# GRU kernel start-up: gate biases put in by matmul, a separate buffer for the first inputs, weight loads split over two DMA queues, and the semaphore counts that follow

A Trainium2 kernel in raw Bass, reviewed for correctness before it was run.

## The reference

~~~python
import numpy as np
import jax
import jax.numpy as jnp
def _softmax(x, axis=-1):
    return jax.nn.softmax(x, axis=axis)
def _gelu(x):
    return jax.nn.gelu(x, approximate=True)
def _silu(x):
    return jax.nn.silu(x)
def _sigmoid(x):
    return jax.nn.sigmoid(x)
def _layernorm(x, axis=-1, eps=1e-05):
    m = jnp.mean(x, axis=axis, keepdims=True)
    v = jnp.var(x, axis=axis, keepdims=True)
    return (x - m) / jnp.sqrt(v + eps)
def _scatter_add(tgt, idx, src, axis=0):
    return tgt.at[idx].add(src)
def _segment_sum(src, seg, n):
    return jax.ops.segment_sum(src, seg, n)
kernel_name = 'mk_cond_resid_d1_seqx_r2_73e926'
def setup_inputs(seed: int=0):
    np.random.seed(seed)
    _w = jnp.asarray
    def _rec_inputs():
        import jax
        import jax.numpy as jnp
        _rk = jax.random.key(seed)
        x = 0.0001044 + 1 * jax.random.normal(jax.random.fold_in(_rk, 1), (16, 512, 512), jnp.float32)
        _lenS = 512 - jax.random.randint(jax.random.fold_in(_rk, 7), (16,), 0, max(1, 512 // 4) + 1, jnp.int32)
        _lenS2 = 512 - jax.random.randint(jax.random.fold_in(_rk, 8), (16,), 0, max(1, 512 // 4) + 1, jnp.int32)
        cond_1024 = 0.00141218 + 0.997886 * jax.random.normal(jax.random.fold_in(_rk, 11), (16, 512), jnp.float32)
        return (x, cond_1024)
    x, cond_1024 = _rec_inputs()
    def _L0_cond_setup():
        import jax, jax.numpy as jnp
        import numpy as np
        B, T, C = (64, 256, 512)
        key = jax.random.key(seed)
        ks = jax.random.split(key, 17)
        s_in = 1.0 / np.sqrt(C)
        def lin(kw, kb, fan_in):
            s = 1.0 / np.sqrt(fan_in)
            W = jax.random.uniform(kw, (C, fan_in), jnp.float32, -s, s)
            b = jax.random.uniform(kb, (C,), jnp.float32, -s, s)
            return (W, b)
        Wxz, bxz = lin(ks[0], ks[1], C)
        Whz, bhz = lin(ks[2], ks[3], C)
        Wxr, bxr = lin(ks[4], ks[5], C)
        Whr, bhr = lin(ks[6], ks[7], C)
        Wxh, bxh = lin(ks[8], ks[9], C)
        Whh, bhh = lin(ks[10], ks[11], C)
        Whq, bhq = lin(ks[12], ks[13], C)
        X = jax.random.normal(ks[14], (B, T, C), jnp.float32)
        h0 = jax.random.normal(ks[15], (B, C), jnp.float32)
        return {'X': X, 'h0': h0, 'Wxz': Wxz, 'bxz': bxz, 'Whz': Whz, 'bhz': bhz, 'Wxr': Wxr, 'bxr': bxr, 'Whr': Whr, 'bhr': bhr, 'Wxh': Wxh, 'bxh': bxh, 'Whh': Whh, 'bhh': bhh, 'Whq': Whq, 'bhq': bhq}
    _L0_cond_all = _L0_cond_setup()
    _L0_cond_in = {k: v for k, v in _L0_cond_all.items() if k in ('Wxz', 'bxz', 'Whz', 'bhz', 'Wxr', 'bxr', 'Whr', 'bhr', 'Wxh', 'bxh', 'Whh', 'bhh', 'Whq', 'bhq')}
    del _L0_cond_all
    return {'x': x, 'cond_1024': cond_1024, 'L0_cond_Wxz': _L0_cond_in['Wxz'], 'L0_cond_bxz': _L0_cond_in['bxz'], 'L0_cond_Whz': _L0_cond_in['Whz'], 'L0_cond_bhz': _L0_cond_in['bhz'], 'L0_cond_Wxr': _L0_cond_in['Wxr'], 'L0_cond_bxr': _L0_cond_in['bxr'], 'L0_cond_Whr': _L0_cond_in['Whr'], 'L0_cond_bhr': _L0_cond_in['bhr'], 'L0_cond_Wxh': _L0_cond_in['Wxh'], 'L0_cond_bxh': _L0_cond_in['bxh'], 'L0_cond_Whh': _L0_cond_in['Whh'], 'L0_cond_bhh': _L0_cond_in['bhh'], 'L0_cond_Whq': _L0_cond_in['Whq'], 'L0_cond_bhq': _L0_cond_in['bhq']}
def reference(x, cond_1024, L0_cond_Wxz, L0_cond_bxz, L0_cond_Whz, L0_cond_bhz, L0_cond_Wxr, L0_cond_bxr, L0_cond_Whr, L0_cond_bhr, L0_cond_Wxh, L0_cond_bxh, L0_cond_Whh, L0_cond_bhh, L0_cond_Whq, L0_cond_bhq):
    import jax
    import jax.numpy as jnp
    def _L0_cond_ref(X, h0, Wxz, bxz, Whz, bhz, Wxr, bxr, Whr, bhr, Wxh, bxh, Whh, bhh, Whq, bhq):
        import jax, jax.numpy as jnp
        import numpy as np
        B, T, C = (64, 256, 512)
        Xz = jnp.einsum('btc,hc->tbh', X, Wxz) + bxz
        Xr = jnp.einsum('btc,hc->tbh', X, Wxr) + bxr
        Xh = jnp.einsum('btc,hc->tbh', X, Wxh) + bxh
        def step(H, xs):
            xz, xr, xh = xs
            Z = jax.nn.sigmoid(xz + H @ Whz.T + bhz)
            R = jax.nn.sigmoid(xr + H @ Whr.T + bhr)
            H_tilda = jnp.tanh(xh + R * H @ Whh.T + bhh)
            H_new = Z * H + (1.0 - Z) * H_tilda
            Y = H_new @ Whq.T + bhq
            return (H_new, Y)
        _, Ys = jax.lax.scan(step, h0, (Xz, Xr, Xh))
        return jnp.transpose(Ys, (1, 0, 2))
    x = x + _L0_cond_ref(x, cond_1024, L0_cond_Wxz, L0_cond_bxz, L0_cond_Whz, L0_cond_bhz, L0_cond_Wxr, L0_cond_bxr, L0_cond_Whr, L0_cond_bhr, L0_cond_Wxh, L0_cond_bxh, L0_cond_Whh, L0_cond_bhh, L0_cond_Whq, L0_cond_bhq)
    return x
_drawn_inputs = setup_inputs
def setup_inputs(seed=0):
    import zlib
    import numpy as np
    out = dict(_drawn_inputs(seed))
    spreads = {}
    factors = {'cond_1024': 3.353,
     'L0_cond_bxz': 22.801,
     'L0_cond_Whz': 4.098,
     'L0_cond_bhz': 24.378,
     'L0_cond_Wxr': 8.0,
     'L0_cond_bxr': 200.0,
     'L0_cond_Whr': 8.0,
     'L0_cond_bhr': 200.0,
     'L0_cond_bxh': 4.701,
     'L0_cond_bhh': 4.614}
    for name, (base, spread) in spreads.items():
        noise = np.random.default_rng([zlib.crc32(name.encode()), seed]).standard_normal(out[name].shape)
        drawn = base * np.exp(spread * noise) if base else spread * noise
        out[name] = jnp.asarray(drawn.astype(out[name].dtype))
    for name, factor in factors.items():
        out[name] = (out[name] * factor).astype(out[name].dtype)
    return out
~~~

## The kernel before

This version passed the check below.

~~~python
from contextlib import ExitStack
import concourse.bass as bass
from concourse import mybir
F32 = mybir.dt.float32
ALU = mybir.AluOpType
ACT = mybir.ActivationFunctionType
P = 128
G = 4
Q = 32
B = 16
C = G * P
R, Z, H = range(3)
PARTS = [(0, 1), (1, 2), (2, 4)]
N = len(PARTS)
def gru(nc, x_t, x_res, h0, w_x, w_h, w_q, b_gate, b_out, out):
    turns = x_t.shape[0]
    pairs = 2 * turns
    half = G // 2
    W = P + P // 2
    CW = G * W
    YW = P // 2
    with ExitStack() as ctx:
        def sb(name, shape):
            return ctx.enter_context(nc.sbuf_tensor(name, shape, F32))
        def bank(name, banks=1):
            return ctx.enter_context(nc.psum_tensor(name, [P, 512 * banks], F32))
        def sem(name):
            return ctx.enter_context(nc.semaphore(name))
        wx = [sb(f"wx_{n}", [P, G, CW]) for n in "vu"]
        wh = [sb(f"wh{g}", [P, G, C]) for g in range(3)]
        wq = sb("wq", [P, G, C])
        w_sum = [sb(f"t{n}", [P, half, CW]) for n in range(1, 5)]
        bias_in = sb("bias_in", [P, 2, 2, W])
        bias_rows = sb("bias_rows", [P, 2, W])
        bias_out = sb("bias_out", [P, P])
        xr = sb("xr", [P, 2, G, Q])
        x_b1 = sb("x_b1", [P, half, Q])
        x_sum = {n: sb(f"s{n}", [P, half, Q]) for n in range(1, 5)}
        p16 = sb("p16", [P, W])
        p167 = sb("p167", [P, W])
        wq_sum = [sb(f"yt{n}", [P, half, G * YW]) for n in range(1, 5)]
        h_sum = {n: sb(f"ys{n}", [P, half, Q]) for n in range(1, 5)}
        q16 = sb("q16", [P, YW])
        q167 = sb("q167", [P, YW])
        bias_q = sb("bias_q", [P, 3 * YW])
        y_io = sb("y_io", [P, 2, P])
        scanned = sb("scanned", [P, 2, G, 3 * B, 2])
        states = scanned[:, :, :, :, 1]
        h0_in = sb("h0_in", [P, G, B])
        zeros = sb("zeros", [P, P])
        scan_by = sb("scan_by", [P, G, B, 2])
        scan_on = sb("scan_on", [P, G, B, 2])
        z_not, cand, kept = scan_by[:, :, :, 1], scan_on[:, :, :, 0], scan_on[:, :, :, 1]
        reset_state = sb("reset_state", [P, G, 2 * B])
        pre_t = [sb(f"pre_t{g}", [P, G, Q]) for g in range(3)]
        r_gate = sb("r_gate", [P, G, B])
        z_gate = sb("z_gate", [P, G, B])
        gates = [bank(f"gates{a}", 2) for a in range(2)]
        y_bank = bank("y_bank")
        p16_bank = bank("p16_bank")
        p5_bank = bank("p5_bank")
        p7_bank = bank("p7_bank")
        zeros_ready = sem("zeros_ready")
        zeroed = sem("zeroed")
        wx_loaded = [sem("wv_loaded"), sem("wu_loaded")]
        wh_loaded = [sem(f"wh_loaded{g}") for g in range(3)]
        wq_loaded = sem("wq_loaded")
        bias_out_loaded = sem("bias_out_loaded")
        t_ready = [sem(f"t{n}_ready") for n in range(1, 5)]
        bias_loaded = sem("bias_loaded")
        bias_ready = sem("bias_ready")
        h0_loaded = sem("h0_loaded")
        h0_ready = sem("h0_ready")
        banks_primed = sem("banks_primed")
        x_filled = sem("x_filled")
        p5_filled = sem("p5_filled")
        q_filled = sem("q_filled")
        y_filled = sem("y_filled")
        xr_loaded = sem("xr_loaded")
        xr_used = sem("xr_used")
        s1_ready = sem("s1_ready")
        s2_ready = sem("s2_ready")
        s4_ready = sem("s4_ready")
        s3_ready = sem("s3_ready")
        xb_loaded = sem("xb_loaded")
        xb_used = sem("xb_used")
        p1_done = sem("p1_done")
        p56_done = sem("p56_done")
        p7_done = sem("p7_done")
        p16_copied = sem("p16_copied")
        p167_ready = sem("p167_ready")
        va_put = sem("va_put")
        ua_put = sem("ua_put")
        vb_put = sem("vb_put")
        ub_put = sem("ub_put")
        yt_ready = [sem(f"yt{n}_ready") for n in range(1, 5)]
        bias_q_ready = sem("bias_q_ready")
        ys13_ready = sem("ys13_ready")
        ys2_ready = sem("ys2_ready")
        ys4_ready = sem("ys4_ready")
        q1_done = sem("q1_done")
        q2_done = sem("q2_done")
        q6_done = sem("q6_done")
        q57_done = sem("q57_done")
        q34_done = sem("q34_done")
        q16_copied = sem("q16_copied")
        q167_ready = sem("q167_ready")
        yv_a_put = sem("yv_a_put")
        y_u_put = sem("y_u_put")
        yv_b_put = sem("yv_b_put")
        y_loaded = [sem("y_loaded0"), sem("y_loaded1")]
        y_projected = sem("y_projected")
        y_added = sem("y_added")
        stored = [sem("stored0"), sem("stored1")]
        pre_done = [sem("r_pre_done"), sem("z_pre_done"), sem("h_pre_done")]
        r_turned = [sem(f"r_turned{h}") for h in range(N)]
        z_turned = sem("z_turned")
        h_turned = [sem(f"h_turned{h}") for h in range(N)]
        r_ready = [sem(f"r_ready{h}") for h in range(N)]
        z_ready = sem("z_ready")
        cand_ready = [sem(f"cand_ready{h}") for h in range(N)]
        reset_ready = [sem(f"reset_ready{h}") for h in range(N)]
        state_ready = [sem(f"state_ready{h}") for h in range(N)]
        block = ctx.enter_context(nc.Block())
        Z_AT = 512 - P
        R_AT = (512, 512 + W)
        H_AT = 512 + P // 2
        Q16_AT, Q5_AT, Q7_AT, Y_AT = 0, YW, 2 * YW, (3 * YW, 3 * YW + P)
        def flat(t):
            return t.rearrange("p m b -> p (m b)")
        def v_cols(par):
            return gates[par][:, Z_AT:Z_AT + W]
        def u_cols(par):
            return gates[par][:, H_AT:H_AT + W]
        def gate_rows(g, par, rows):
            if g == R:
                return gates[par][rows, 512:512 + 2 * W].rearrange("p (a c) -> p a c", a=2)[:, :, 0:P // 2]
            at = Z_AT if g == Z else H_AT
            return gates[par][rows, at:at + P]
        def gate_part(g, par, a, b):
            at = R_AT[a // half] - (a // half) * (P // 2) if g == R else Z_AT if g == Z else H_AT
            return gates[par][:, at + Q * a:at + Q * b]
        def state_before(c):
            par, s = divmod(c, 2)
            return states[:, 1 - par, :, 2 * B:3 * B] if s == 0 else states[:, par, :, B:2 * B]
        def turn_loop(eng, turn):
            turn(0, first=True, last=False)
            with eng.Fori(1, turns - 1) as i:
                turn(i, first=False, last=False)
            turn(turns - 1, first=False, last=True)
        @block.sync
        def _(sp):
            def load_xr(n):
                sp.dma_start(xr[:], x_t[n]).then_inc(xr_loaded, 16)
            def load_xb(n):
                sp.dma_start(x_b1[:], x_t[n][:, 1, half:G]).then_inc(xb_loaded, 16)
            def load_res(k, par):
                sp.dma_start(y_io[:, par], x_res[k]).then_inc(y_loaded[par], 16)
            def store(k, par):
                sp.wait_ge(y_added, k + 1)
                sp.dma_start(out[k], y_io[:, par]).then_inc(stored[par], 16)
            def turn(i, reload, last):
                if not last:
                    sp.wait_ge(xr_used, i + 1)
                    sp.wait_ge(s3_ready, i)
                    load_xr(i + 1)
                if reload:
                    for par in range(2):
                        sp.wait_ge(stored[par], 16 * (i - 1))
                        load_res(2 * i - 2 + par, par)
                if not last:
                    sp.wait_ge(xb_used, i)
                    load_xb(i + 1)
                for par in range(2):
                    store(2 * i - 2 + par, par)
            load_xr(0)
            sp.dma_start(wx[0][:], w_x[0]).then_inc(wx_loaded[0], 16)
            sp.dma_start(bias_in[:], b_gate).then_inc(bias_loaded, 16)
            sp.dma_start(wx[1][:], w_x[1]).then_inc(wx_loaded[1], 16)
            sp.dma_start(h0_in[:], h0).then_inc(h0_loaded, 16)
            for g in range(3):
                sp.dma_start(wh[g][:], w_h[g]).then_inc(wh_loaded[g], 16)
            sp.wait_ge(xr_used, 1)
            load_xr(1)
            load_xb(1)
            sp.wait_ge(wh_loaded[H], 16)
            sp.dma_start(bias_out[:], b_out).then_inc(bias_out_loaded, 16)
            sp.dma_start(wq[:], w_q).then_inc(wq_loaded, 16)
            load_res(0, 0)
            load_res(1, 1)
            turn(1, reload=False, last=False)
            with sp.Fori(2, turns - 1) as i:
                turn(i, reload=True, last=False)
            turn(turns - 1, reload=True, last=True)
            for par in range(2):
                sp.wait_ge(stored[par], 16 * (turns - 1))
                load_res(pairs - 2 + par, par)
            for par in range(2):
                store(pairs - 2 + par, par)
            for par in range(2):
                sp.wait_ge(stored[par], 16 * turns)
        @block.gpsimd
        def _(pool):
            def sum_1(n):
                pool.wait_ge(xr_loaded, 16 * (n + 1))
                nc.gpsimd.tensor_tensor(x_sum[1][:], xr[:, 1, 0:half], xr[:, 1, half:G], ALU.add).then_inc(s1_ready, 1)
            def sum_2(n):
                pool.wait_ge(s1_ready, n)
                nc.gpsimd.tensor_tensor(x_sum[2][:], x_sum[1][:], xr[:, 0, 0:half], ALU.subtract).then_inc(s2_ready, 1)
            def sum_4(n):
                pool.wait_ge(s2_ready, n)
                nc.gpsimd.tensor_tensor(x_sum[4][:], xr[:, 0, half:G], x_sum[2][:], ALU.subtract).then_inc(s4_ready, 1)
            def sum_3():
                nc.gpsimd.tensor_tensor(x_sum[3][:], xr[:, 0, 0:half], xr[:, 1, 0:half], ALU.subtract
                                        ).then_inc(s3_ready, 1)
            def output_biases():
                pool.wait_ge(bias_out_loaded, 16)
                nc.gpsimd.tensor_copy(bias_q[:, 0:YW], bias_out[:, 0:YW])
                nc.gpsimd.tensor_tensor(bias_q[:, YW:2 * YW], bias_out[:, YW:P], bias_out[:, 0:YW], ALU.subtract)
                nc.gpsimd.memset(bias_q[:, 2 * YW:3 * YW], 0.0).then_inc(bias_q_ready, 1)
            def turn(i, first, last):
                if first:
                    output_biases()
                if not last:
                    pool.wait_ge(state_ready[N - 1], 4 * i + 2)
                    sum_1(i + 1)
                    pool.wait_ge(z_turned, 4 * i + 2)
                    sum_2(i + 1)
                    pool.wait_ge(z_turned, 4 * i + 3)
                    sum_3()
                    pool.wait_ge(z_turned, 4 * i + 4)
                    sum_4(i + 1)
            nc.gpsimd.memset(zeros[:], 0.0).then_inc(zeros_ready, 1)
            nc.gpsimd.memset(scanned[:], 0.0).then_inc(zeroed, 1)
            nc.gpsimd.memset(scan_by[:], 0.0).then_inc(zeroed, 1)
            nc.gpsimd.memset(reset_state[:], 0.0).then_inc(zeroed, 1)
            pool.wait_ge(zeroed, 3)
            pool.wait_ge(h0_loaded, 16)
            nc.gpsimd.tensor_copy(states[:, 1, :, 2 * B:3 * B], h0_in[:]).then_inc(h0_ready, 1)
            turn_loop(pool, turn)
        @block.tensor
        def _(pe):
            ALL, WIDE, NARROW = (0, W), (0, P), (P, W)
            def products(to, at, of, w, m, cols, start=False, stop=False):
                a, b = cols
                for j in range(G):
                    mm = nc.tensor.matmul(to[Q * j:Q * (j + 1), at + a:at + b], of[:, m, :], w[:, m, W * j + a:W * j + b],
                                          start=start, stop=stop, skip_group_check=True)
                return mm
            def y_product(at, of, w):
                for m in range(half):
                    for j in range(G):
                        mm = nc.tensor.matmul(y_bank[Q * j:Q * (j + 1), at:at + YW], of(m), w(m, j), start=False,
                                              stop=(m == half - 1), skip_group_check=True)
                return mm
            def state(par, part):
                return lambda m: states[:, par, part * half + m, B:3 * B]
            def state_sum(n):
                return lambda m: h_sum[n][:, m, :]
            def wq_part(part, col):
                return lambda m, j: wq[:, part * half + m, P * j + col:P * j + col + YW]
            def wq_of(n):
                return lambda m, j: wq_sum[n - 1][:, m, YW * j:YW * (j + 1)]
            def q1():
                y_product(Q16_AT, state(0, 0), wq_part(0, 0)).then_inc(q1_done, 1)
            def q2():
                y_product(Y_AT[0], state(0, 1), wq_part(1, 0)).then_inc(q2_done, 1)
            def q3():
                y_product(Y_AT[0] + YW, state_sum(4), wq_part(1, YW)).then_inc(q34_done, 1)
            def q4():
                y_product(Y_AT[1], state(1, 1), wq_of(4))
            def q5():
                y_product(Q5_AT, state_sum(1), wq_of(1))
            def q6():
                y_product(Q16_AT, state_sum(2), wq_of(2)).then_inc(q6_done, 1)
            def q7():
                y_product(Q7_AT, state_sum(3), wq_of(3)).then_inc(q57_done, 1)
            def project_y(par):
                to, at = ((p7_bank, 0), (y_bank, Y_AT[1]))[par]
                for m in range(G):
                    for j in range(G):
                        mm = nc.tensor.matmul(to[Q * j:Q * (j + 1), at:at + P],
                                              states[:, par, m, B:3 * B], wq[:, m, P * j:P * (j + 1)], start=False,
                                              stop=(m == G - 1), skip_group_check=True)
                return mm
            def recur(g, i, c, first=False):
                t = 4 * i + c
                par, s = divmod(c, 2)
                if first and c == 0:
                    pe.wait_ge(wh_loaded[g], 16)
                for m in range(G):
                    for h, (a, _) in enumerate(PARTS):
                        if m == a and g == R:
                            pe.wait_ge(state_ready[h], t + 1)
                        if m == a and g == H:
                            pe.wait_ge(reset_ready[h], t + 1)
                    if g == H:
                        of = reset_state[:, m, B:2 * B] if s == 0 else reset_state[:, m, :]
                    else:
                        of = state_before(c)[:, m] if s == 0 else states[:, par, m, 0:2 * B]
                    rows = B if s == 0 else 2 * B
                    for j in range(G):
                        w = wh[g][:, m, P * j:P * (j + 1)]
                        if g == R:
                            w = w.rearrange("p (a c) -> p a c", a=2)
                        mm = nc.tensor.matmul(gate_rows(g, par, slice(Q * j, Q * j + rows)), of, w, start=False,
                                              stop=(m == G - 1), skip_group_check=True)
                mm.then_inc(pre_done[g], 1)
            def p1(m, cols):
                return products(p16_bank, 0, xr[:, 0, 0:half], wx[0][:, 0:half], m, cols,
                                start=(m == 0 and cols[0] == 0), stop=(m == half - 1))
            def p6(m, cols):
                return products(p16_bank, 0, x_sum[2], w_sum[1], m, cols, stop=(m == half - 1))
            def p5(m, cols):
                return products(p5_bank, 0, x_sum[1], w_sum[0], m, cols, stop=(m == half - 1))
            def p7(m, cols):
                return products(p7_bank, 0, x_sum[3], w_sum[2], m, cols, start=(m == 0 and cols[0] == 0),
                                stop=(m == half - 1))
            def p2(m, cols):
                return products(gates[0], Z_AT, xr[:, 0, half:G], wx[0][:, half:G], m, cols)
            def p3(m):
                return products(gates[0], H_AT, x_sum[4], wx[1][:, half:G], m, ALL)
            def p4(m, cols):
                return products(gates[1], Z_AT, x_b1, w_sum[3], m, cols)
            def keep_busy(groups):
                for _ in range(groups):
                    for j in range(G):
                        nc.tensor.matmul(p7_bank[Q * j:Q * (j + 1), 0:P], zeros[:, 0:Q], zeros[:], start=True, stop=True)
            def turn(i, first, last):
                recur(R, i, 0, first)
                if first:
                    keep_busy(4)
                recur(Z, i, 0, first)
                if first:
                    keep_busy(5)
                else:
                    pe.wait_ge(yt_ready[1], 1)
                    pe.wait_ge(ys2_ready, i)
                    q6()
                recur(H, i, 0, first)
                if not first:
                    pe.wait_ge(t_ready[2], 1)
                    pe.wait_ge(s3_ready, i)
                    p7(0, ALL)
                    p7(1, ALL).then_inc(p7_done, 1)
                    pe.wait_ge(yt_ready[2], 1)
                    pe.wait_ge(q16_copied, i)
                    q5()
                    q7()
                if not last:
                    pe.wait_ge(xr_loaded, 16 * (i + 2))
                    p1(0, WIDE)
                recur(R, i, 1)
                recur(Z, i, 1)
                if not last:
                    p1(0, NARROW)
                    p1(1, NARROW)
                recur(H, i, 1)
                if not last:
                    p1(1, WIDE).then_inc(p1_done, 1)
                if not first:
                    pe.wait_ge(xb_loaded, 16 * i)
                    pe.wait_ge(t_ready[3], 1)
                    pe.wait_ge(vb_put, i)
                    for m in range(half):
                        for cols in (WIDE, NARROW):
                            mm = p4(m, cols)
                    mm.then_inc(xb_used, 1)
                if not last:
                    if first:
                        pe.wait_ge(t_ready[0], 1)
                    pe.wait_ge(s1_ready, i + 1)
                    pe.wait_ge(p5_filled, i + 1)
                    p5(0, ALL)
                    p5(1, NARROW)
                recur(R, i, 2)
                recur(Z, i, 2)
                if not first:
                    pe.wait_ge(yt_ready[3], 1)
                    if last:
                        pe.wait_ge(yv_b_put, i)
                    else:
                        pe.wait_ge(q_filled, i + 1)
                    q4()
                recur(H, i, 2)
                if not last:
                    if first:
                        pe.wait_ge(t_ready[1], 1)
                    pe.wait_ge(s2_ready, i + 1)
                    pe.wait_ge(va_put, i + 1)
                    p6(0, ALL)
                    p6(1, ALL)
                    p5(1, WIDE).then_inc(p56_done, 1)
                if not first:
                    pe.wait_ge(ys4_ready, i)
                    q3()
                if not last:
                    if first:
                        pe.wait_ge(wq_loaded, 16)
                        pe.wait_ge(q_filled, 1)
                    q1()
                recur(R, i, 3)
                recur(Z, i, 3)
                if not last:
                    p2(0, WIDE)
                recur(H, i, 3)
                if last:
                    pe.wait_ge(y_filled, 2)
                    project_y(0).then_inc(y_projected, 1)
                else:
                    pe.wait_ge(ua_put, i + 1)
                    p2(0, NARROW)
                    for cols in (WIDE, NARROW):
                        p2(1, cols)
                    pe.wait_ge(s4_ready, i + 1)
                    for m in range(half):
                        mm = p3(m)
                    mm.then_inc(xr_used, 1)
                    pe.wait_ge(yv_a_put, i + 1)
                    q2()
            pe.wait_ge(zeros_ready, 1)
            for to, at in ((gates[0], Z_AT), (gates[0], 512), (gates[1], Z_AT), (gates[1], 512), (y_bank, 0), (p5_bank, 0)):
                for j in range(G):
                    nc.tensor.matmul(to[Q * j:Q * (j + 1), at:at + P], zeros[:, 0:Q], zeros[:], start=True, stop=True)
            for to, at in ((gates[0], 512), (gates[1], 512), (p5_bank, 0), (y_bank, 0), (y_bank, P), (y_bank, 2 * P)):
                for j in range(G):
                    mm = nc.tensor.matmul(to[Q * j:Q * (j + 1), at + P:at + 2 * P], zeros[:, 0:Q], zeros[:], start=False,
                                          stop=True, skip_group_check=True)
            mm.then_inc(banks_primed, 1)
            pe.wait_ge(x_filled, 2)
            pe.wait_ge(xr_loaded, 16)
            pe.wait_ge(wx_loaded[0], 16)
            for par in range(2):
                for m in range(G):
                    for cols in (WIDE, NARROW):
                        products(gates[par], Z_AT, xr[:, par], wx[0], m, cols)
            keep_busy(6)
            pe.wait_ge(wx_loaded[1], 16)
            for par in range(2):
                for m in range(G):
                    mm = products(gates[par], H_AT, xr[:, par], wx[1], m, ALL)
            mm.then_inc(xr_used, 1)
            turn_loop(pe, turn)
            for h in range(N):
                pe.wait_ge(state_ready[h], 2 * pairs + 1)
            project_y(1).then_inc(y_projected, 1)
        @block.scalar
        def _(act):
            def fill_p5():
                nc.scalar.copy(p5_bank[:, 0:W], bias_rows[:, 1]).then_inc(p5_filled, 1)
            def fill_q():
                nc.scalar.copy(y_bank[:, 0:3 * YW], bias_q[:]).then_inc(q_filled, 1)
            def copy_q1(i):
                act.wait_ge(q1_done, i + 1)
                nc.scalar.copy(y_bank[:, Y_AT[0]:Y_AT[0] + YW], y_bank[:, Q16_AT:Q16_AT + YW]).then_inc(yv_a_put, 1)
            def copy_p16(n):
                act.wait_ge(p56_done, n)
                nc.scalar.copy(p16[:], p16_bank[:, 0:W]).then_inc(p16_copied, 1)
            def turn(i, first, last):
                for c in range(4):
                    t = 4 * i + c
                    mine = slice(B * (c % 2), B * (c % 2 + 1))
                    if c == 2:
                        if first:
                            act.wait_ge(bias_q_ready, 1)
                        else:
                            act.wait_ge(y_u_put, i)
                            nc.scalar.copy(y_bank[:, Y_AT[1]:Y_AT[1] + YW], q167[:]).then_inc(yv_b_put, 1)
                        if not last:
                            fill_q()
                    elif c == 3:
                        if not last:
                            copy_p16(i + 1)
                        if not first:
                            act.wait_ge(y_added, 2 * i)
                        if not last:
                            copy_q1(i)
                        else:
                            nc.scalar.copy(p7_bank[:, 0:P], bias_out[:]).then_inc(y_filled, 1)
                            nc.scalar.copy(y_bank[:, Y_AT[1]:Y_AT[1] + P], bias_out[:]).then_inc(y_filled, 1)
                    for h, (a, b) in enumerate(PARTS):
                        act.wait_ge(r_turned[h], t + 1)
                        nc.scalar.activation(r_gate[:, a:b], pre_t[R][:, a:b, mine], ACT.Sigmoid
                                             ).then_inc(r_ready[h], 1)
                    act.wait_ge(z_turned, t + 1)
                    nc.scalar.activation(z_not, pre_t[Z][:, :, mine], ACT.Sigmoid, scale=-1.0)
                    nc.scalar.activation(z_gate[:], pre_t[Z][:, :, mine], ACT.Sigmoid).then_inc(z_ready, 1)
                    if c == 0 and not first:
                        act.wait_ge(q6_done, i)
                        nc.scalar.copy(q16[:], y_bank[:, Q16_AT:Q16_AT + YW]).then_inc(q16_copied, 1)
                    elif c == 1 and not last:
                        if not first:
                            act.wait_ge(ub_put, i)
                        fill_p5()
                    for h, (a, b) in enumerate(PARTS):
                        act.wait_ge(h_turned[h], t + 1)
                        nc.scalar.activation(cand[:, a:b], pre_t[H][:, a:b, mine], ACT.Tanh
                                             ).then_inc(cand_ready[h], 1)
            act.wait_ge(bias_ready, 1)
            act.wait_ge(banks_primed, 1)
            for par in range(2):
                nc.scalar.copy(gates[par][:, Z_AT:Z_AT + 2 * W], bias_rows[:].rearrange("p a c -> p (a c)")
                               ).then_inc(x_filled, 1)
            turn_loop(act, turn)
        @block.vector
        def _(dve):
            def turn_pre(g, par, part, done):
                a, b = part
                nc.vector.transpose(flat(pre_t[g][:, a:b]), gate_part(g, par, a, b)).then_inc(done, 1)
            def add_y(par, loads, y):
                dve.wait_ge(y_loaded[par], 16 * loads)
                nc.vector.tensor_tensor(y_io[:, par, :], y, y_io[:, par, :], ALU.add).then_inc(y_added, 1)
            def outputs(par):
                return y_bank[:, Y_AT[par]:Y_AT[par] + P]
            def state_sums(i):
                h_a0, h_a1, h_b0, h_b1 = (states[:, par, part * half:(part + 1) * half, B:3 * B]
                                          for par in range(2) for part in range(2))
                for h in range(N):
                    dve.wait_ge(state_ready[h], 4 * i + 1)
                nc.vector.tensor_tensor(h_sum[1][:], h_b0, h_b1, ALU.add)
                nc.vector.tensor_tensor(h_sum[3][:], h_a0, h_b0, ALU.subtract).then_inc(ys13_ready, 1)
                dve.wait_ge(ys13_ready, i)
                nc.vector.tensor_tensor(h_sum[2][:], h_sum[1][:], h_a0, ALU.subtract).then_inc(ys2_ready, 1)
                dve.wait_ge(ys2_ready, i)
                nc.vector.tensor_tensor(h_sum[4][:], h_a1, h_sum[2][:], ALU.subtract).then_inc(ys4_ready, 1)
            def put_y(i):
                q5, q7 = (y_bank[:, at:at + YW] for at in (Q5_AT, Q7_AT))
                dve.wait_ge(q16_copied, i)
                dve.wait_ge(q57_done, i)
                nc.vector.tensor_tensor(q167[:], q16[:], q7, ALU.add).then_inc(q167_ready, 1)
                nc.vector.tensor_tensor(y_bank[:, Y_AT[0] + YW:Y_AT[0] + P], q16[:], q5, ALU.add)
                dve.wait_ge(q167_ready, i)
                nc.vector.tensor_tensor(y_bank[:, Y_AT[1] + YW:Y_AT[1] + P], q167[:], q5, ALU.add).then_inc(y_u_put, 1)
            def put_va(n):
                dve.wait_ge(p1_done, n)
                nc.vector.tensor_tensor(v_cols(0), p16_bank[:, 0:W], bias_rows[:, 0], ALU.add).then_inc(va_put, 1)
            def put_ua(n):
                dve.wait_ge(p16_copied, n)
                nc.vector.tensor_tensor(u_cols(0), p16[:], p5_bank[:, 0:W], ALU.add).then_inc(ua_put, 1)
            def put_ub(n):
                dve.wait_ge(p7_done, n)
                nc.vector.tensor_tensor(p167[:], p16[:], p7_bank[:, 0:W], ALU.add).then_inc(p167_ready, 1)
                dve.wait_ge(p167_ready, n)
                nc.vector.tensor_tensor(u_cols(1), p167[:], p5_bank[:, 0:W], ALU.add).then_inc(ub_put, 1)
            def output_weight_sums(first, last):
                low, high = (wq[:].rearrange("p m (j c) -> p m j c", j=G)[:, :, :, c:c + YW] for c in (0, YW))
                t = [w[:].rearrange("p m (j c) -> p m j c", j=G) for w in wq_sum]
                operands = (high[:, 0:half], low[:, 0:half]), (high[:, half:G], t[0]), (high[:, half:G], high[:, 0:half]), \
                    (low[:, half:G], t[1])
                for n in range(first - 1, last):
                    if n % 2 == 1:
                        dve.wait_ge(yt_ready[n // 2], 1)
                    nc.vector.tensor_tensor(t[n], *operands[n], ALU.subtract).then_inc(yt_ready[n], 1)
            def put_vb():
                nc.vector.tensor_tensor(v_cols(1), p167[:], bias_rows[:, 0], ALU.add).then_inc(vb_put, 1)
            def renew(t, h, par, s):
                a, b = PARTS[h]
                dve.wait_ge(cand_ready[h], t + 1)
                for m in range(a, b):
                    mm = nc.vector.tensor_tensor_scan(
                        scanned[:, par, m, (1 + s) * B:(2 + s) * B, :].rearrange("p b k -> p (b k)"),
                        scan_by[:, m].rearrange("p b k -> p (b k)"), scan_on[:, m].rearrange("p b k -> p (b k)"),
                        0.0, ALU.mult, ALU.add)
                mm.then_inc(state_ready[h], 1)
            def turn(i, first, last):
                for c in range(4):
                    t = 4 * i + c
                    par, s = divmod(c, 2)
                    old = state_before(c)
                    if c == 0 and not first:
                        state_sums(i)
                    elif c == 1 and not first:
                        put_ub(i)
                    elif c == 2 and first:
                        dve.wait_ge(wq_loaded, 16)
                        output_weight_sums(1, 2)
                    elif c == 2:
                        put_y(i)
                    elif c == 3:
                        if not first:
                            dve.wait_ge(q34_done, i)
                            if not last:
                                dve.wait_ge(q1_done, i + 1)
                            add_y(0, i, outputs(0))
                        if not last:
                            put_ua(i + 1)
                        if not first:
                            add_y(1, i, outputs(1))
                        if first:
                            output_weight_sums(3, 3)
                    dve.wait_ge(pre_done[R], t + 1)
                    for h in range(N):
                        turn_pre(R, par, PARTS[h], r_turned[h])
                    for h, (a, b) in enumerate(PARTS):
                        dve.wait_ge(r_ready[h], t + 1)
                        nc.vector.tensor_tensor(reset_state[:, a:b, B:2 * B], r_gate[:, a:b], old[:, a:b], ALU.mult
                                                ).then_inc(reset_ready[h], 1)
                    if first and c == 0:
                        nc.vector.tensor_tensor(w_sum[2][:], wx[1][:, half:G], wx[1][:, 0:half], ALU.subtract
                                                ).then_inc(t_ready[2], 1)
                    dve.wait_ge(pre_done[Z], t + 1)
                    turn_pre(Z, par, (0, G), z_turned)
                    if c == 1 and not first:
                        put_vb()
                    elif c == 3 and first:
                        output_weight_sums(4, 4)
                    elif c == 2 and not last:
                        put_va(i + 1)
                    dve.wait_ge(z_ready, t + 1)
                    nc.vector.tensor_tensor(kept, z_gate[:], old, ALU.mult)
                    if first and c == 0:
                        dve.wait_ge(t_ready[1], 1)
                        nc.vector.tensor_tensor(w_sum[3][:], wx[0][:, half:G], w_sum[1][:], ALU.subtract
                                                ).then_inc(t_ready[3], 1)
                    dve.wait_ge(pre_done[H], t + 1)
                    for h in range(N):
                        turn_pre(H, par, PARTS[h], h_turned[h])
                    for h in range(N):
                        renew(t, h, par, s)
            dve.wait_ge(bias_loaded, 16)
            nc.vector.tensor_tensor(bias_rows[:], bias_in[:, 0], bias_in[:, 1], ALU.add).then_inc(bias_ready, 1)
            dve.wait_ge(wx_loaded[0], 16)
            dve.wait_ge(wx_loaded[1], 16)
            nc.vector.tensor_tensor(w_sum[0][:], wx[1][:, 0:half], wx[0][:, 0:half], ALU.subtract
                                    ).then_inc(t_ready[0], 1)
            dve.wait_ge(t_ready[0], 1)
            nc.vector.tensor_tensor(w_sum[1][:], wx[1][:, half:G], w_sum[0][:], ALU.subtract).then_inc(t_ready[1], 1)
            dve.wait_ge(h0_ready, 1)
            for h in range(N):
                dve.sem_inc(state_ready[h], 1)
            turn_loop(dve, turn)
            dve.wait_ge(y_projected, 1)
            add_y(0, turns, p7_bank[:, 0:P])
            dve.wait_ge(y_projected, 2)
            add_y(1, turns, outputs(1))
_W = "L0_cond_"
def kernel(**inputs):
    import numpy as _np
    import concourse.bacc as _bacc
    from concourse import mybir as _mybir
    from concourse.bass_utils import run_bass_kernel_spmd as _run
    x = _np.asarray(inputs["x"])
    batch, steps, chans = x.shape
    pairs = steps // 2
    def by_block(v):
        return v.reshape(*v.shape[:-1], G, Q, G).swapaxes(-1, -2).reshape(v.shape)
    def weight(name, blocked):
        w = _np.asarray(inputs[_W + name]).T.reshape(P, G, C)
        return by_block(w) if blocked else w
    def bias(name):
        return _np.asarray(inputs[_W + name])
    def in_vu(r, z, h):
        r, z, h = (v.reshape(*v.shape[:-1], G, P) for v in (r, z, h))
        return _np.concatenate([z, r[..., :P // 2], h, r[..., P // 2:]], axis=-1)
    def in_rows(v):
        return _np.repeat(v.reshape(G, -1), Q, axis=0)
    data = {
        "x_t": x.reshape(batch, pairs // 2, 2, 2, P, G).transpose(1, 4, 2, 5, 3, 0).reshape(pairs // 2, P, 2, G, Q),
        "x_res": x.reshape(batch, pairs, 2, G, P).transpose(1, 3, 2, 0, 4).reshape(pairs, P, P),
        "h0": _np.asarray(inputs["cond_1024"]).T.reshape(P, G, batch),
        "b_gate": _np.stack([in_rows(in_vu(*(by_block(bias(a + g)) for g in "rzh"))).reshape(P, 2, -1)
                             for a in ("bx", "bh")], axis=1),
        "b_out": in_rows(bias("bhq")),
        "w_q": weight("Whq", False),
    }
    vu = in_vu(*(weight("Wx" + g, True) for g in "rzh"))
    for n, part in zip("vu", _np.split(vu, 2, axis=-1)):
        data["w_x" + n] = part.reshape(P, G, -1)
    for g in "rzh":
        data["w_h" + g] = weight("Wh" + g, True)
    nc = _bacc.Bacc("TRN2", target_bir_lowering=False, num_devices=1)
    arrays, a = {}, {}
    for name, v in data.items():
        v = _np.ascontiguousarray(v)
        arrays[f"in_{name}"] = v
        a[name] = nc.dram_tensor(f"in_{name}", v.shape, _mybir.dt.from_np(v.dtype), kind="ExternalInput").ap()
    out = nc.dram_tensor("out", (pairs, P, P), _mybir.dt.float32, kind="ExternalOutput").ap()
    gru(nc, a["x_t"], a["x_res"], a["h0"], [a["w_x" + n] for n in "vu"], [a["w_h" + g] for g in "rzh"], a["w_q"],
        a["b_gate"], a["b_out"], out)
    r = _run(nc, [arrays], core_ids=[0])
    y = _np.asarray(r.results[0]["out"]).reshape(pairs, G, 2, batch, P)
    return _np.ascontiguousarray(y.transpose(3, 0, 2, 1, 4)).reshape(batch, steps, chans)
~~~

## The change

The change shortens the start of the kernel. Weights arrive in halves on the SP and ACT queues, and the first turn's inputs get their own buffer `x_first`, so `load_xr(1)` need not wait for the first products. The gate banks are seeded with `bx + bh` by a two-row matmul against `ones`, which replaces zero priming plus ScalarE fills, and ScalarE then reads `bias_rows` back from `gates[1]`. The second pair's first products move into turn 0 in place of `keep_busy`, one weight sum is cut in two, and the last output projection waits for each state part separately.

~~~diff
--- before.py
+++ after.py
@@ -29,12 +29,14 @@
         wx = [sb(f"wx_{n}", [P, G, CW]) for n in "vu"]
         wh = [sb(f"wh{g}", [P, G, C]) for g in range(3)]
         wq = sb("wq", [P, G, C])
         w_sum = [sb(f"t{n}", [P, half, CW]) for n in range(1, 5)]
-        bias_in = sb("bias_in", [P, 2, 2, W])
+        bias_in = sb("bias_in", [2, G, 2 * W])
+        ones = sb("ones", [2, Q])
         bias_rows = sb("bias_rows", [P, 2, W])
         bias_out = sb("bias_out", [P, P])
         xr = sb("xr", [P, 2, G, Q])
+        x_first = sb("x_first", [P, 2, G, Q])
         x_b1 = sb("x_b1", [P, half, Q])
         x_sum = {n: sb(f"s{n}", [P, half, Q]) for n in range(1, 5)}
         p16 = sb("p16", [P, W])
         p167 = sb("p167", [P, W])
@@ -63,17 +65,19 @@
         zeros_ready = sem("zeros_ready")
         zeroed = sem("zeroed")
         wx_loaded = [sem("wv_loaded"), sem("wu_loaded")]
         wh_loaded = [sem(f"wh_loaded{g}") for g in range(3)]
+        wh_upper_loaded = sem("wh_upper_loaded")
         wq_loaded = sem("wq_loaded")
         bias_out_loaded = sem("bias_out_loaded")
         t_ready = [sem(f"t{n}_ready") for n in range(1, 5)]
         bias_loaded = sem("bias_loaded")
+        biases_in = sem("biases_in")
         bias_ready = sem("bias_ready")
         h0_loaded = sem("h0_loaded")
         h0_ready = sem("h0_ready")
-        banks_primed = sem("banks_primed")
-        x_filled = sem("x_filled")
+        ones_ready = sem("ones_ready")
+        x_first_loaded = sem("x_first_loaded")
         p5_filled = sem("p5_filled")
         q_filled = sem("q_filled")
         y_filled = sem("y_filled")
         xr_loaded = sem("xr_loaded")
@@ -160,9 +164,9 @@
                 sp.wait_ge(y_added, k + 1)
                 sp.dma_start(out[k], y_io[:, par]).then_inc(stored[par], 16)
             def turn(i, reload, last):
                 if not last:
-                    sp.wait_ge(xr_used, i + 1)
+                    sp.wait_ge(xr_used, i)
                     sp.wait_ge(s3_ready, i)
                     load_xr(i + 1)
                 if reload:
                     for par in range(2):
@@ -172,19 +176,16 @@
                     sp.wait_ge(xb_used, i)
                     load_xb(i + 1)
                 for par in range(2):
                     store(2 * i - 2 + par, par)
-            load_xr(0)
-            sp.dma_start(wx[0][:], w_x[0]).then_inc(wx_loaded[0], 16)
-            sp.dma_start(bias_in[:], b_gate).then_inc(bias_loaded, 16)
-            sp.dma_start(wx[1][:], w_x[1]).then_inc(wx_loaded[1], 16)
-            sp.dma_start(h0_in[:], h0).then_inc(h0_loaded, 16)
-            for g in range(3):
-                sp.dma_start(wh[g][:], w_h[g]).then_inc(wh_loaded[g], 16)
-            sp.wait_ge(xr_used, 1)
+            for n in range(2):
+                sp.dma_start(wx[n][:, 0:half], w_x[n][:, 0:half]).then_inc(wx_loaded[n], 16)
+            for g in (R, Z):
+                sp.dma_start(wh[g][:, 0:half], w_h[g][:, 0:half]).then_inc(wh_loaded[g], 16)
+            sp.dma_start(wh[H][:, 0:half], w_h[H][:, 0:half]).then_inc(wh_loaded[H], 16)
             load_xr(1)
             load_xb(1)
-            sp.wait_ge(wh_loaded[H], 16)
+            sp.wait_ge(wh_upper_loaded, 16)
             sp.dma_start(bias_out[:], b_out).then_inc(bias_out_loaded, 16)
             sp.dma_start(wq[:], w_q).then_inc(wq_loaded, 16)
             load_res(0, 0)
             load_res(1, 1)
@@ -201,9 +202,9 @@
                 sp.wait_ge(stored[par], 16 * turns)
         @block.gpsimd
         def _(pool):
             def sum_1(n):
-                pool.wait_ge(xr_loaded, 16 * (n + 1))
+                pool.wait_ge(xr_loaded, 16 * n)
                 nc.gpsimd.tensor_tensor(x_sum[1][:], xr[:, 1, 0:half], xr[:, 1, half:G], ALU.add).then_inc(s1_ready, 1)
             def sum_2(n):
                 pool.wait_ge(s1_ready, n)
                 nc.gpsimd.tensor_tensor(x_sum[2][:], x_sum[1][:], xr[:, 0, 0:half], ALU.subtract).then_inc(s2_ready, 1)
@@ -230,8 +231,9 @@
                     sum_3()
                     pool.wait_ge(z_turned, 4 * i + 4)
                     sum_4(i + 1)
             nc.gpsimd.memset(zeros[:], 0.0).then_inc(zeros_ready, 1)
+            nc.gpsimd.memset(ones[:], 1.0).then_inc(ones_ready, 1)
             nc.gpsimd.memset(scanned[:], 0.0).then_inc(zeroed, 1)
             nc.gpsimd.memset(scan_by[:], 0.0).then_inc(zeroed, 1)
             nc.gpsimd.memset(reset_state[:], 0.0).then_inc(zeroed, 1)
             pool.wait_ge(zeroed, 3)
@@ -277,8 +279,11 @@
                 y_product(Q7_AT, state_sum(3), wq_of(3)).then_inc(q57_done, 1)
             def project_y(par):
                 to, at = ((p7_bank, 0), (y_bank, Y_AT[1]))[par]
                 for m in range(G):
+                    for h, (a, _) in enumerate(PARTS):
+                        if m == a:
+                            pe.wait_ge(state_ready[h], 2 * pairs - 1 + 2 * par)
                     for j in range(G):
                         mm = nc.tensor.matmul(to[Q * j:Q * (j + 1), at:at + P],
                                               states[:, par, m, B:3 * B], wq[:, m, P * j:P * (j + 1)], start=False,
                                               stop=(m == G - 1), skip_group_check=True)
@@ -286,10 +291,12 @@
             def recur(g, i, c, first=False):
                 t = 4 * i + c
                 par, s = divmod(c, 2)
                 if first and c == 0:
-                    pe.wait_ge(wh_loaded[g], 16)
+                    pe.wait_ge(wh_loaded[g], 16 if g == H else 32)
                 for m in range(G):
+                    if first and c == 0 and g == H and m == half:
+                        pe.wait_ge(wh_upper_loaded, 16)
                     for h, (a, _) in enumerate(PARTS):
                         if m == a and g == R:
                             pe.wait_ge(state_ready[h], t + 1)
                         if m == a and g == H:
@@ -325,15 +332,24 @@
             def keep_busy(groups):
                 for _ in range(groups):
                     for j in range(G):
                         nc.tensor.matmul(p7_bank[Q * j:Q * (j + 1), 0:P], zeros[:, 0:Q], zeros[:], start=True, stop=True)
+            def first_products(par, n):
+                pe.wait_ge(wx_loaded[n], 32)
+                for m in range(G):
+                    if n == 1:
+                        products(gates[par], H_AT, x_first[:, par], wx[1], m, ALL)
+                    else:
+                        for cols in (WIDE, NARROW):
+                            products(gates[par], Z_AT, x_first[:, par], wx[0], m, cols)
             def turn(i, first, last):
                 recur(R, i, 0, first)
                 if first:
-                    keep_busy(4)
+                    pe.wait_ge(bias_ready, 1)
+                    first_products(1, 0)
                 recur(Z, i, 0, first)
                 if first:
-                    keep_busy(5)
+                    first_products(1, 1)
                 else:
                     pe.wait_ge(yt_ready[1], 1)
                     pe.wait_ge(ys2_ready, i)
                     q6()
@@ -347,9 +363,9 @@
                     pe.wait_ge(q16_copied, i)
                     q5()
                     q7()
                 if not last:
-                    pe.wait_ge(xr_loaded, 16 * (i + 2))
+                    pe.wait_ge(xr_loaded, 16 * (i + 1))
                     p1(0, WIDE)
                 recur(R, i, 1)
                 recur(Z, i, 1)
                 if not last:
@@ -359,9 +375,9 @@
                 if not last:
                     p1(1, WIDE).then_inc(p1_done, 1)
                 if not first:
                     pe.wait_ge(xb_loaded, 16 * i)
-                    pe.wait_ge(t_ready[3], 1)
+                    pe.wait_ge(t_ready[3], 2)
                     pe.wait_ge(vb_put, i)
                     for m in range(half):
                         for cols in (WIDE, NARROW):
                             mm = p4(m, cols)
@@ -418,32 +434,28 @@
                     mm.then_inc(xr_used, 1)
                     pe.wait_ge(yv_a_put, i + 1)
                     q2()
             pe.wait_ge(zeros_ready, 1)
-            for to, at in ((gates[0], Z_AT), (gates[0], 512), (gates[1], Z_AT), (gates[1], 512), (y_bank, 0), (p5_bank, 0)):
+            for to, at in ((y_bank, 0), (p5_bank, 0)):
                 for j in range(G):
                     nc.tensor.matmul(to[Q * j:Q * (j + 1), at:at + P], zeros[:, 0:Q], zeros[:], start=True, stop=True)
-            for to, at in ((gates[0], 512), (gates[1], 512), (p5_bank, 0), (y_bank, 0), (y_bank, P), (y_bank, 2 * P)):
+            for to, at in ((p5_bank, 0), (y_bank, 0), (y_bank, P), (y_bank, 2 * P)):
                 for j in range(G):
-                    mm = nc.tensor.matmul(to[Q * j:Q * (j + 1), at + P:at + 2 * P], zeros[:, 0:Q], zeros[:], start=False,
-                                          stop=True, skip_group_check=True)
-            mm.then_inc(banks_primed, 1)
-            pe.wait_ge(x_filled, 2)
-            pe.wait_ge(xr_loaded, 16)
-            pe.wait_ge(wx_loaded[0], 16)
+                    nc.tensor.matmul(to[Q * j:Q * (j + 1), at + P:at + 2 * P], zeros[:, 0:Q], zeros[:], start=False,
+                                     stop=True, skip_group_check=True)
+            pe.wait_ge(ones_ready, 1)
+            pe.wait_ge(bias_loaded, 16)
             for par in range(2):
-                for m in range(G):
-                    for cols in (WIDE, NARROW):
-                        products(gates[par], Z_AT, xr[:, par], wx[0], m, cols)
+                for at, cols in ((Z_AT, P), (512, 2 * P)):
+                    for j in range(G):
+                        mm = nc.tensor.matmul(gates[par][Q * j:Q * (j + 1), at:at + cols], ones[:],
+                                              bias_in[:, j, at - Z_AT:at - Z_AT + cols], start=True, stop=True)
+            mm.then_inc(biases_in, 1)
+            pe.wait_ge(x_first_loaded, 16)
+            first_products(0, 0)
             keep_busy(6)
-            pe.wait_ge(wx_loaded[1], 16)
-            for par in range(2):
-                for m in range(G):
-                    mm = products(gates[par], H_AT, xr[:, par], wx[1], m, ALL)
-            mm.then_inc(xr_used, 1)
+            first_products(0, 1)
             turn_loop(pe, turn)
-            for h in range(N):
-                pe.wait_ge(state_ready[h], 2 * pairs + 1)
             project_y(1).then_inc(y_projected, 1)
         @block.scalar
         def _(act):
             def fill_p5():
@@ -495,13 +507,19 @@
                     for h, (a, b) in enumerate(PARTS):
                         act.wait_ge(h_turned[h], t + 1)
                         nc.scalar.activation(cand[:, a:b], pre_t[H][:, a:b, mine], ACT.Tanh
                                              ).then_inc(cand_ready[h], 1)
-            act.wait_ge(bias_ready, 1)
-            act.wait_ge(banks_primed, 1)
-            for par in range(2):
-                nc.scalar.copy(gates[par][:, Z_AT:Z_AT + 2 * W], bias_rows[:].rearrange("p a c -> p (a c)")
-                               ).then_inc(x_filled, 1)
+            act.dma_start(bias_in[:], b_gate).then_inc(bias_loaded, 16)
+            act.dma_start(x_first[:], x_t[0]).then_inc(x_first_loaded, 16)
+            act.dma_start(h0_in[:], h0).then_inc(h0_loaded, 16)
+            for n in range(2):
+                act.dma_start(wx[n][:, half:G], w_x[n][:, half:G]).then_inc(wx_loaded[n], 16)
+            for g in (R, Z):
+                act.dma_start(wh[g][:, half:G], w_h[g][:, half:G]).then_inc(wh_loaded[g], 16)
+            act.dma_start(wh[H][:, half:G], w_h[H][:, half:G]).then_inc(wh_upper_loaded, 16)
+            act.wait_ge(biases_in, 1)
+            nc.scalar.copy(bias_rows[:].rearrange("p a c -> p (a c)"), gates[1][:, Z_AT:Z_AT + 2 * W]
+                           ).then_inc(bias_ready, 1)
             turn_loop(act, turn)
         @block.vector
         def _(dve):
             def turn_pre(g, par, part, done):
@@ -609,19 +627,19 @@
                     dve.wait_ge(z_ready, t + 1)
                     nc.vector.tensor_tensor(kept, z_gate[:], old, ALU.mult)
                     if first and c == 0:
                         dve.wait_ge(t_ready[1], 1)
-                        nc.vector.tensor_tensor(w_sum[3][:], wx[0][:, half:G], w_sum[1][:], ALU.subtract
+                    if first and c < half:
+                        nc.vector.tensor_tensor(w_sum[3][:, c], wx[0][:, half + c], w_sum[1][:, c], ALU.subtract
                                                 ).then_inc(t_ready[3], 1)
                     dve.wait_ge(pre_done[H], t + 1)
                     for h in range(N):
                         turn_pre(H, par, PARTS[h], h_turned[h])
                     for h in range(N):
                         renew(t, h, par, s)
-            dve.wait_ge(bias_loaded, 16)
-            nc.vector.tensor_tensor(bias_rows[:], bias_in[:, 0], bias_in[:, 1], ALU.add).then_inc(bias_ready, 1)
-            dve.wait_ge(wx_loaded[0], 16)
-            dve.wait_ge(wx_loaded[1], 16)
+            dve.wait_ge(bias_ready, 1)
+            dve.wait_ge(wx_loaded[0], 32)
+            dve.wait_ge(wx_loaded[1], 32)
             nc.vector.tensor_tensor(w_sum[0][:], wx[1][:, 0:half], wx[0][:, 0:half], ALU.subtract
                                     ).then_inc(t_ready[0], 1)
             dve.wait_ge(t_ready[0], 1)
             nc.vector.tensor_tensor(w_sum[1][:], wx[1][:, half:G], w_sum[0][:], ALU.subtract).then_inc(t_ready[1], 1)
@@ -657,10 +675,9 @@
     data = {
         "x_t": x.reshape(batch, pairs // 2, 2, 2, P, G).transpose(1, 4, 2, 5, 3, 0).reshape(pairs // 2, P, 2, G, Q),
         "x_res": x.reshape(batch, pairs, 2, G, P).transpose(1, 3, 2, 0, 4).reshape(pairs, P, P),
         "h0": _np.asarray(inputs["cond_1024"]).T.reshape(P, G, batch),
-        "b_gate": _np.stack([in_rows(in_vu(*(by_block(bias(a + g)) for g in "rzh"))).reshape(P, 2, -1)
-                             for a in ("bx", "bh")], axis=1),
+        "b_gate": _np.stack([in_vu(*(by_block(bias(a + g)) for g in "rzh")) for a in ("bx", "bh")]),
         "b_out": in_rows(bias("bhq")),
         "w_q": weight("Whq", False),
     }
     vu = in_vu(*(weight("Wx" + g, True) for g in "rzh"))
~~~

## The check

The check is the build for the chip, then a run in the instruction-level simulator with its race detector on. The run must end, and the outputs must be finite and agree with the reference within bounds. The ways it can end:

A. it passes
B. a data race: two accesses to the same memory (SBUF, PSUM or DRAM) that nothing orders, a PSUM bank conflict among them
C. a semaphore race: a wait that different increments can meet, or an increment or clear that is not ordered with a wait and can change what the wait sees
D. deadlock or hang: instructions wait on each other for ever, whether the build finds the cycle, the simulator stops, or the run times out
E. NaN or inf turns up in an output or on the way
F. wrong values: finite, but they differ from the reference by more than the check allows
G. a read of memory that was never written or still holds another tile's data, or an access out of bounds
H. the build refuses the kernel: no space, an operand or instruction that the hardware rules do not allow, or a check of the builder such as low-precision accumulation
I. the chip stops the program with an error

## The review, before the run

**Bias seeding.**
- `b_gate` is now (2, 4, 384) and matches `bias_in` [2, G, 2W].
- The matmuls write columns 384:512 from `bias_in` 0:128 and 512:768 from 128:384. Each stays in one bank, on quadrant `Q*j`.
- With K=2 and `ones` as stationary operand, every row gets bx+bh. The column order z, r-low, h, r-high agrees with `gate_rows`.
- There is one `start=True` per bank and quadrant. As the Trainium skill's PSUM page says, it clears the bits of the whole bank on that quadrant. No second start follows there, so `first_products` and `recur` accumulate.
- All of 384:768 on 128 partitions is written before ScalarE reads it.

**Reading `gates[1]` back.**
- `biases_in` sits on the last bias matmul, and PE completes in order. It therefore also covers the priming of `p5_bank` and `y_bank`, which `banks_primed` used to cover for `fill_p5` and `fill_q`.
- While ScalarE reads `gates[1]`, PE touches only `gates[0]` and `p7_bank`. The next PE write to `gates[1]` follows `pe.wait_ge(bias_ready, 1)`.
- `fill_p5` reads `bias_rows`, which the same engine wrote, with no direct wait. The order is transitive: `bias_ready`, then `dve.wait_ge(bias_ready, 1)`, then `r_turned`, then ScalarE's wait.

**Load semaphores.**
- `wx_loaded[n]` gets 16 from SP and 16 from ACT. PE and DVE both wait for 32.
- `wh_loaded[R]` and `wh_loaded[Z]` get 32, and the wait is 32.
- `wh_loaded[H]` gets 16 from SP only. The upper half has `wh_upper_loaded`, waited at `m == half`.
- The Trainium skill's DMA page warns that a partial count on a shared semaphore does not say which transfer landed. Every wait on a shared one asks for the full total, so no other set of increments meets it.

**`xr` recount.**
- The first load is now x_t[1], so after `load_xr(n)` the count is 16n. `sum_1(n)` waits 16n and PE in turn i waits 16(i+1).
- The prologue increment of `xr_used` is gone, so turn i leaves i+1. SP waits i before `load_xr(i+1)`, which is the end of PE turn i-1.
- Pool's reads are covered too: PE waits `s4_ready` before `xr_used`, and SP waits `s3_ready`.
- `x_first` is written once and never reused.

**First turn.**
- Pair 1's products run after `recur(R, 0, 0)` and `recur(Z, 0, 0)`. `gates[1]` is first needed at c=2.
- DVE transposes out of `gates[0]` meanwhile, in other banks.

**`w_sum[3]`.** Slices c=0 and c=1 are written in turn 0, giving two increments. PE waits `t_ready[3]` for 2. `t_ready[1]` is waited at c=0, before both reads of `w_sum[1]`.

**Final projection.**
- `state_ready` starts at 1, so it reaches t+2 after step t.
- `project_y(0)` needs t=509, which is 511 = 2*256-1. `project_y(1)` needs t=511, which is 513. Both match the formula.
- `PARTS` starts at m = 0, 1, 2, and h=2 covers m=3.
- PE may now write `y_bank` while DVE still renews later parts. DVE touches only SBUF there, and its next PSUM read is `p7_bank`. The bias fill of `y_bank` is behind `y_filled` 2.

**Deadlock.** ACT issues its eight DMAs before any wait, and SP issues its halves and `load_xr(1)` before any wait. PE's bias matmuls depend only on Pool memsets and `bias_loaded`. DVE waits `bias_ready`, which needs nothing from DVE. No cycle appears.

**Space and numerics.** The extra SBUF is about 4 KiB per partition, on roughly 110 KiB. PSUM stays at eight banks. The bias sum is fp32 as before.

**Least trust.** The semaphores fed by two queues deserve the least trust, since the old kernel had none. Next comes the small K=2 matmul at column tile 96. Neither breaks a stated rule.

Chances: A 88%, B 3%, C 3%, D 1%, E 1%, F 1%, G 1%, H 2%, I 0%.

Forecast: A

## The result

The version passed the check. It also gave the right result on a Trainium2 chip.

## Which parts matter

Each of these was run through the same check:

- the change without its part at lines 176 to 281 (from `load_xr(0)`) of the kernel before: failed with a data race ("RaceCondition: Single-core race (core 0) / WRITE(bias_in) without proper synchronization with prior op WRITE(bias_in) that updates bias_loaded to 16, but this WRITE only waited on bias_loaded >= 0. Both are SDMA packets (numbered per (queue, engine) ring, over the whole run, in the order their producers registered them): prior is packets on HWDGE queue of Activation (qActDynamicHW) engines 0,1 (#0 on engine 0); current is packets on HWDGE queue of SP (qSPDynamicHW) engines 0,1 (#2 on engine 0): different DMA queues, and nothing but a waited semaphore ord")

## Why

The pass rests on five places. One run with a part left out is shown. The rest is read from the code, and the slips named below were not run unless marked otherwise.

**One start-up writer per region.** Each start-up transfer appears once: SP loads `wx[n][:, 0:half]` and `wh[g][:, 0:half]`, ACT loads the `half:G` slices, and `bias_in`, `x_first` and `h0_in` come from ACT alone. The run without the part at lines 176 to 281 kept the old SP loads beside the new ACT loads. It failed with "WRITE(bias_in) without proper synchronization", one write on the Activation queue and one on the SP queue. So the new ACT loads, without the removal on SP, leave that race. The message shown names one race, so it settles nothing about the other edits in that range.

**Semaphores fed by two queues.** `wx_loaded[n]`, `wh_loaded[R]` and `wh_loaded[Z]` each collect 16 from SP and 16 from ACT. Their waits ask for 32, in `pe.wait_ge(wx_loaded[n], 32)`, in DVE's two waits and in `16 if g == H else 32`. Nothing short of all the increments reaches 32. A wait left at 16 could be met by either half, or by parts of both, while PE or DVE reads the other. For `H` the halves have separate semaphores, and PE waits for `wh_upper_loaded` at `m == half`, before the first upper slice.

**The recount of `xr`.** The first load into `xr` is now `load_xr(1)`, so `load_xr(n)` brings `xr_loaded` to 16n, and PE turn i brings `xr_used` to i+1. These places moved together: `sum_1`, PE's `16 * (i + 1)`, SP's `sp.wait_ge(xr_used, i)`, and in the prologue PE's `pe.wait_ge(xr_loaded, 16)`, PE's increment of `xr_used` and SP's `sp.wait_ge(xr_used, 1)` before `load_xr(1)`, which are all gone. Had SP kept `i + 1`, its turn 1 would wait for `xr_used` at 2 before it issues `load_xr(2)`. PE's turn 1 waits for `xr_loaded` at 32 before the products that end in that increment. Neither could move.

**The bias in `gates[1]`.** PE puts in bx+bh with `start=True` once per bank and quadrant, and no later start touches those banks. ScalarE copies columns 384 to 767 to `bias_rows` after `biases_in`. PE next writes `gates[1]` only after `pe.wait_ge(bias_ready, 1)`; until then it writes `gates[0]` and `p7_bank`. That wait is backed by another: `recur(R, 0, 0)` has already waited for `state_ready` at 1, which DVE raises only after its own `dve.wait_ge(bias_ready, 1)`. With no order at all the matmuls could meet ScalarE's read in the same banks, and `bias_rows` could hold part of the products. The last bias matmul also stands behind the priming of `p5_bank` and `y_bank`, so `biases_in` replaces `banks_primed` for the later fills.

**Split sum and last projection.** `w_sum[3]` is written in slices 0 and 1 in turn 0, which makes two increments, and PE waits for 2. `state_ready` starts at 1 and stands at t+2 after step t. `2 * pairs - 1 + 2 * par` gives 511 and 513, which are steps 509 and 511, the second step of each pair in the last turn. For `par` 0 the wait adds nothing, since `recur(R, i, 3)` has already waited for 512. For `par` 1 it replaces the removed loop.

**Not settled.** No run shows which of these waits are strictly needed. For example, `vb_put` comes later on DVE than both slices of `w_sum[3]`, so the count of 2 may be backed by another wait. The gain in start-up time is not shown either.

## On a chip

The chip run gave the right result, but one correct run does not cover every arrival order of the halves on the two queues. The Trainium skill's page "DMA: Bandwidth & Descriptors" says that only the full count means the data has landed, and the code asks for 32 wherever both queues feed one semaphore. That the simulator's timing of the two queues matches the chip's rests on nothing shown.

## The review in hindsight

The forecast was right. The step that decided it was the count on shared semaphores, "Every wait on a shared one asks for the full total, so no other set of increments meets it", together with the `xr` recount, worked with the new values on all three engines. The read-back of `gates[1]` was also closed by a line that orders it, `pe.wait_ge(bias_ready, 1)`, though `state_ready` orders it through DVE as well.

One real gap remains. The review says that ACT issues eight DMAs and that SP "issues its halves", but it never checks that each destination is now written by only one start-up transfer. The run with a part left out failed on exactly that, with two unordered writes of `bias_in`. Setting the deleted SP lines against the added ACT lines, buffer by buffer, would have closed it: the loads of `bias_in`, `h0_in` and the `half:G` weight slices occur only on ACT, those of the `0:half` weight slices only on SP.

## What to carry to other kernels

When loads move from one DMA queue to another, list every destination and check that just one queue still writes each region. Leaving the old load beside the new one, with nothing to order the two, is a write-write race even though both move the same data, as the run with the SP part left out showed. Where two transfers that can be in flight together share a semaphore, make every wait ask for the full total, or give each transfer its own. When a prologue step drops out of a counted chain, recount the waits on all engines together.
